# A change to a kernel

A Trainium2 kernel in raw Bass. Each change is traced through the code before it is run; then its result is given, and at the end why.

## The inputs

From the reference program:

~~~python
kernel_name = 'mk_gnn_ffn_d1_gnn_r8_6e23d5'
~~~

The reference program's inputs, by name, type and shape:

~~~text
x: float32 [6250, 256]
src: int32 [100000]
dst: int32 [100000]
edge_attr_256: float32 [100000, 256]
L0_gnn_W1: float32 [512, 256]
L0_gnn_b1: float32 [256]
L0_gnn_W2: float32 [256, 256]
L0_gnn_b2: float32 [256]
L0_gnn_W3: float32 [256, 256]
L0_gnn_b3: float32 [256]
L0_ffn_W_fx: float32 [256, 512]
L0_ffn_b_fx: float32 [512]
L0_ffn_W_x: float32 [256, 512]
L0_ffn_b_x: float32 [512]
L0_ffn_W_slice: float32 [64, 64]
L0_ffn_b_slice: float32 [64]
L0_ffn_W_q: float32 [64, 64]
L0_ffn_W_k: float32 [64, 64]
L0_ffn_W_v: float32 [64, 64]
L0_ffn_W_out: float32 [512, 256]
L0_ffn_b_out: float32 [256]
L0_ffn_temperature: float32 [1, 8, 1, 1]
~~~

## The kernel

This version passes the check below. Parts that the changes do not touch are left out, as marked.

~~~python
from contextlib import ExitStack
import concourse.bass as bass
from concourse import mybir
F32 = mybir.dt.float32
BF16 = mybir.dt.bfloat16
I32 = mybir.dt.int32
U16 = mybir.dt.uint16
ALU = mybir.AluOpType
ACT = mybir.ActivationFunctionType
AX = mybir.AxisListType
P = 128
UNROLL = 4
# ... lines 13 to 26 left out
def past(t, n):
    return not isinstance(t, int) or t >= n
def before(t, n):
    return not isinstance(t, int) or t < n
def sums_ahead(c, groups):
    if isinstance(c, int):
        return 2 * min(c, PAIRED) + CHUNK_GROUPS * max(0, c - PAIRED)
    return c * 2 if groups == 2 else c * CHUNK_GROUPS - 2 * PAIRED
def run_chunks(eng, step, peel_front, last_trip, total, apart=False):
# ... lines 36 to 38 left out
    for lo, hi, groups in loops if apart else [(peel_front, PAIRED // UNROLL, 2)]:
        with eng.Fori(lo, hi) as i:
# ... lines 41 to 44 left out
    with eng.Fori(PAIRED // UNROLL + 1, last_trip) as i:
# ... lines 46 to 49 left out
def run_steps(eng, step, total, peel_front, loop_trips):
    first = peel_front * UNROLL
    for t in range(first):
        step(t, t % UNROLL, t // UNROLL)
    with eng.Fori(peel_front, peel_front + loop_trips) as i:
        for s in range(UNROLL):
            step(i * UNROLL + s, s, i)
    for t in range((peel_front + loop_trips) * UNROLL, total):
        step(t, t % UNROLL, t // UNROLL)
def build(nc, x, dst, edges, w1, b1, w2, b2, w3, b3, w_fx, b_fx, w_x, b_x, w_slice, b_slice,
          w_q, w_k, w_v, w_out, b_out, temperature, out):
    N, F = x.shape
    E = edges.shape[0]
    KF = F // P
    H = temperature.shape[1]
    D, G = w_slice.shape
    S = H * G
    PAIRS = S // P
    TILES = -(-N // P)
# ... lines 69 to 74 left out
    CHUNK_EDGES = CHUNK_GROUPS * GROUP
    FULL_CHUNKS = E // CHUNK_EDGES
    TAIL_GROUPS = GROUPS - FULL_CHUNKS * CHUNK_GROUPS
    EDGE_TRIPS = FULL_CHUNKS // UNROLL
    PAIRED_TRIPS = PAIRED // UNROLL
    FEW = CHUNKS - PAIRED
    ALL_SUMS = 2 * PAIRED + CHUNK_GROUPS * (FULL_CHUNKS - PAIRED) + TAIL_GROUPS
    WIDE = 488
    WIDES = -(-(N + WINDOW) // WIDE)
    AGG = WIDE * WIDES
    CLEAR_A = KF * AGG * 5 // 8
    SCALE = float(D) ** -0.5
# ... lines 87 to 92 stand in the diff
        def sem(name):
            return ctx.enter_context(nc.semaphore(name))
        x_sb = sb("x_sb", [P, TILES, F])
        big = sb("big", [P, KF * AGG + KF * NPAD])
        agg = big[:, 0:KF * AGG].rearrange("p (h n) -> p h n", h=KF)
        h1x = big[:, KF * AGG:].rearrange("p (h n) -> p h n", h=KF)
# ... lines 99 to 102 left out
        ring_mem = sb("ring_mem", [P, UNROLL * CHUNK_GROUPS * ROWS_PER_PART * F])
# ... lines 104 to 107 left out
        h1_t = part(0, 1024).rearrange("p (m n) -> p m n", m=KF)
        h2_t = part(1024, 1024).rearrange("p (m n) -> p m n", m=KF)
        wfx_sb = part(2048, 1024).rearrange("p (k n) -> p k n", k=KF)
        wout_sb = part(3072, 1024).rearrange("p (j n) -> p j n", j=PAIRS)
        bout_bc = part(4096, 256)
        wqkv = part(4352, 384).rearrange("p (w n) -> p w n", w=3)
# ... lines 114 to 119 stand in the diff
        den = part(1024, 256)
        raw = part(1280, 256)
        tok = part(1536, 256)
        k_t = part(1792, 256)
        ones = part(7936, P // 2)
        att_mx = part(8000, 4)
# ... lines 126 to 131 left out
        stage = soft
# ... lines 133 to 136 left out
        wc = side[:, 0:1024].rearrange("p (k n) -> p k n", k=KF)
        c_bc = side[:, 1024:1536]
        w1b_sb = side[:, 1536:2048].rearrange("p (k n) -> p k n", k=KF)
        m_blk = side[:, 2048:3072].rearrange("p (j n) -> p j n", j=PAIRS)
        halves = side[:, 2048:3072].bitcast(U16).rearrange("p (b h n) -> p b h n", b=2, h=2)
# ... lines 142 to 144 left out
        xn = sb("xn", [P, UNROLL, F])
        xo = xn
        vw = xn[:, :, :]
        ln_t = sb("ln_t", [P, KF, 2 * P])
        w1a_sb = sb("w1a_sb", [P, KF, F])
# ... lines 150 to 158 left out
        ident = sb("ident", [P, P])
        iota_w = sb("iota_w", [P, WINDOW])
        rel = sb("rel", [P, CHUNKS, SUBTILES])
        base_i = xn[:, 2:4, :].rearrange("p b f -> p (b f)").bitcast(I32)
# ... lines 163 to 172 left out
        row_ok = sb("row_ok", [P, 1])
# ... lines 174 to 184 left out
        mx = sb("mx", [P, UNROLL, H])
        sm = sb("sm", [P, UNROLL, H])
        rc = sb("rc", [P, UNROLL, H])
# ... lines 188 to 193 left out
        ps = ctx.enter_context(nc.psum_tensor("ps", [P, 8, 512], F32))
# ... lines 195 to 226 left out
        h1x_ready = sem("h1x_ready")
        wx_ready = sem("wx_ready")
# ... lines 229 to 238 left out
        l2_psum = sem("l2_psum")
        h2_ready = sem("h2_ready")
        l3_psum = sem("l3_psum")
        x2_ready = sem("x2_ready")
# ... lines 243 to 246 left out
        rstd2_ready = sem("rstd2_ready")
        fold_v = sem("fold_v")
# ... lines 249 to 252 left out
        logits_ready = sem("logits_ready")
        biased = sem("biased")
        max_ready = sem("max_ready")
        shifted = sem("shifted")
        exp_ready = sem("exp_ready")
        total_ready = sem("total_ready")
        recip_ready = sem("recip_ready")
        sw_ready = sem("sw_ready")
        xn_used = sem("xn_used")
        split_ready = sem("split_ready")
        turned = [sem(f"turned{b}") for b in range(2)]
        sw_summed = sem("sw_summed")
# ... lines 265 to 268 left out
        att_clear = sem("att_clear")
# ... lines 270 to 277 left out
        def words(v):
            return v.bitcast(U16).rearrange("p (n h) -> p h n", h=2)
# ... lines 280 to 282 left out
        def _(sp):
            def chunk_rows(c, groups):
                rows = edges[bass.ds(c * CHUNK_EDGES, CHUNK_EDGES), :]
# ... lines 286 to 303 left out
            def chunk(c, s, i, groups):
# ... lines 305 to 332 left out
            sp.dma_start(w1b_sb, w1[F:2 * F, :].rearrange("(k p) n -> p k n", p=P)).then_inc(w1b_in, 16)
            for k in range(KF):
                sp.dma_start(wx[k], w_x[k * P:(k + 1) * P, :]).then_inc(fold_in, 16)
            sp.dma_start(b3_bc, b3.rearrange("(a n) -> a n", a=1).broadcast_to([P, F])).then_inc(b3_in, 16)
            sp.dma_start(bx_col, b_x.rearrange("(j p) -> p j", p=P), allow_slow_non_contiguous=True).then_inc(fold_in, 16)
            sp.dma_start(bsl_bc, b_slice.rearrange("(a g) -> a g", a=1).broadcast_to([P, G])).then_inc(fold_in, 16)
# ... lines 339 to 341 left out
            for hh in range(2):
                sp.dma_start(blk_s[hh * D:(hh + 1) * D, hh * G:(hh + 1) * G], w_slice).then_inc(fold_in, 16)
# ... lines 344 to 381 left out
            sp.dma_start(bout_bc, b_out.rearrange("(a n) -> a n", a=1).broadcast_to([P, F])).then_inc(late_in, 16)
# ... lines 383 to 387 left out
            def turn_tile(t, s, i):
                sp.wait_ge(split_ready, t + 1)
                sp.dma_start_transpose(sw_t[:, bass.ds(t, 1), :, :].rearrange("p t h (j n) -> p (t h j) n", n=P),
                                       halves[:, s % 2].rearrange("p h n -> p (h n)")).then_inc(turned[s % 2], 16)
            run_steps(sp, turn_tile, TILES, 1, MLP_CHUNKS - 1)
            def store(t, s, i):
# ... lines 394 to 397 left out
                elif isinstance(t, int) and t == TILES - 1:
                    sp.wait_ge(y_ready, TILES)
                    sp.dma_start(out[t * P:N, :], o_sb[0:LAST_ROWS, s, :]).then_inc(y_out[0], 16)
            run_steps(sp, store, TILES, 0, MLP_CHUNKS)
            sp.wait_ge(y_out[0], 16 * (MLP_CHUNKS + 1))
            sp.wait_ge(y_out[1], 16 * MLP_CHUNKS)
        @block.gpsimd
        def _(pool):
            pool.memset(zero[:, :], 0.0).then_inc(agg_clear, 1)
            pool.memset(dst_few[0:FEW, TAIL_GROUPS * GROUP:CHUNK_EDGES], 0).then_inc(dst_clear, 1)
            pool.memset(ident[:, :], 0.0).then_inc(consts, 1)
            pool.wait_ge(consts, 1)
            pool.affine_select(out=ident[:, :], in_=ident[:, :], compare_op=ALU.not_equal, fill=1.0, base=0,
# ... lines 411 to 422 left out
            def rstd(mv, dest, n, ready, tiles_ready, step_sem, done, count):
                pool.wait_ge(ready, tiles_ready)
                pool.tensor_tensor(var_e[:, 0:n], mv, eps[:, 0:n], ALU.add).then_inc(step_sem, 1)
                pool.wait_ge(step_sem, count)
                pool.tensor_tensor(dest, var_e[:, 0:n], half[:, 0:n], ALU.pow).then_inc(done, 1)
            def ln_pair(i, n):
                pool.wait_ge(mv1_ready, i * 2 + n)
                if past(i, 1):
                    pool.wait_ge(xn1_ready, i * 2)
                pool.tensor_tensor(var_e[:, 0:n], mv1[:, 0:n, 1], eps[:, 0:n], ALU.add)
                pool.tensor_tensor(shift1[:, 0:n], mv1[:, 0:n, 0], minus[:, 0:n], ALU.mult).then_inc(var1_ready, 1)
# ... lines 434 to 436 left out
                pool.tensor_tensor(shift1[:, 0:n], shift1[:, 0:n], rstd1[:, 0:n], ALU.mult).then_inc(rstd1_ready, 1)
            ln_pair(0, 2)
            with pool.Fori(1, EDGE_TRIPS) as i:
                ln_pair(i, 2)
            ln_pair(EDGE_TRIPS, 1)
# ... lines 442 to 445 left out
            def add_b3(i, n):
                pool.tensor_tensor(tiles_of(i * 4, n), tiles_of(i * 4, n),
                                   b3_bc.unsqueeze(1).broadcast_to([P, n, F]), ALU.add).then_inc(xb3_ready, 1)
            def rstd_chunk(i, n):
                rstd(mv4[:, 0:n, 1], rstd2[:, bass.ds(i * 4, n)], n, mv2_ready, i * 4 + n, var2_ready,
                     rstd2_ready, i + 1)
            add_b3(0, 4)
            add_b3(1, 4)
# ... lines 454 to 484 stand in the diff
            for blk in (q_blk, v_blk, a_blk):
                pool.memset(blk, 0.0).then_inc(att_clear, 1)
            pool.wait_ge(late_in, 16 * 10)
            pool.wait_ge(att_t, 11)
            def residual(t, s, i):
                if past(t, UNROLL):
                    pool.wait_ge(y_ready, t - UNROLL + 1)
                pool.tensor_tensor(xo[:, s, :], x_sb[:, bass.ds(t, 1), :].rearrange("p a f -> p (a f)"),
                                   bout_bc, ALU.add).then_inc(xo_ready, 1)
            run_steps(pool, residual, TILES, 1, MLP_CHUNKS - 1)
        @block.scalar
        def _(act):
            act.dma_start(w1a_sb[:, :, :], w1[0:F, :].rearrange("(k p) n -> p k n", p=P)).then_inc(mlp_in, 16)
# ... lines 498 to 500 left out
            act.activation(big[:, 0:CLEAR_A], zero[:, 0:1].broadcast_to([P, CLEAR_A]), ACT.Copy).then_inc(agg_clear, 1)
            act.wait_ge(mlp_in, 16 * 3)
            def norm_rows(i, n):
                act.wait_ge(rstd1_ready, i + 1)
                for a in range(n):
                    act.activation(xn[:, a, :], x_sb[:, bass.ds(i * 2 + a, 1), :].rearrange("p a f -> p (a f)"),
                                   ACT.Identity, bias=shift1[:, a:a + 1], scale=rstd1[:, a:a + 1]).then_inc(xn1_ready, 1)
            def copy_ln_t(i, n, bank):
                act.wait_ge(ln_tp, i + 1)
                act.activation(ln_t[:, :, 0:n * P], ps[:, bank, :].rearrange("p (k c) -> p k c", k=KF)[:, :, 0:n * P],
                               ACT.Copy).then_inc(ln_t_ready, 1)
            def copy_h1x(i, n, m, bank):
                act.wait_ge(h1x_psum, i * 2 + (m + 1))
                act.activation(h1x[:, m, bass.ds(i * 2 * P, n * P)], ps[:, bank, m * 256:m * 256 + n * P],
                               ACT.Identity, bias=b1_sb[:, m:m + 1]).then_inc(h1x_ready, 1)
            def evacuate(c, s, i, groups):
                cols = groups // 2 * F
                act.wait_ge(win_psum, c + 1)
                act.activation(win_sb[:, s % 2, 0:cols], ps[:, SUM_BANKS[s % 2], 0:cols], ACT.Copy).then_inc(win_ready, 1)
                if past(c, UNROLL):
# ... lines 521 to 527 left out
            run_chunks(act, evacuate, 1, EDGE_TRIPS, CHUNKS)
            norm_rows(EDGE_TRIPS, 1)
            copy_h1x(EDGE_TRIPS - 1, 2, 0, 5)
            copy_h1x(EDGE_TRIPS - 1, 2, 1, 4)
            act.wait_ge(fold_t, 1)
            for k in range(KF):
                act.activation(wx_t[:, k].rearrange("p j n -> p (j n)"), ps[:, k, :], ACT.Copy).then_inc(wx_ready, 1)
# ... lines 535 to 568 stand in the diff
            act.wait_ge(xn_used, TILES)
            act.activation(s_t[:, 1, :], ps[:, 5, :], ACT.Copy).then_inc(att_a, 1)
            act.wait_ge(biased, TILES)
            for b in range(2):
                act.wait_ge(turned[b], 16 * 2)
            merge_early(0)
            merge_early(1)
            act.wait_ge(att_clear, 4)
            act.wait_ge(att_p, 1)
            act.activation(q_blk[0:D, :, 0:G], ps[0:D, 0, 0:PAIRS * G].rearrange("p (j g) -> p j g", j=PAIRS),
                           ACT.Copy, scale=SCALE).then_inc(att_a, 1)
            act.wait_ge(att_p, 3)
            for hh in range(2):
                act.activation(v_blk[hh * D:(hh + 1) * D, :, hh * G:(hh + 1) * G],
                               ps[hh * D:(hh + 1) * D, 7, 0:PAIRS * G].rearrange("p (j g) -> p j g", j=PAIRS),
                               ACT.Copy).then_inc(att_a, 1)
            act.wait_ge(att_v, 11)
            act.activation(att, att, ACT.Exp).then_inc(att_a, 1)
            for b in range(2):
                act.wait_ge(att_t, 5 + b)
                act.activation(vw[:, 2 * b:2 * b + 2, :], ps[:, 4 + b, :].rearrange("p (j f) -> p j f", f=F),
                               ACT.Copy).then_inc(att_a, 1)
# ... lines 591 to 593 left out
            for j in (1, 3):
                act.wait_ge(att_t, 8 + j)
                act.activation(m_blk[:, j, :], ps[:, M_BANKS[j], 0:F], ACT.Copy, scale=att_rc[:, j:j + 1]).then_inc(att_a, 1)
            merge_early(2)
            merge_early(3)
            def stage_step(t, s, i):
                if not past(t, UNROLL):
                    return
                if past(t, 2 * UNROLL):
                    act.wait_ge(y_psum, t - UNROLL + 1)
                act.activation(words(stage[:, s, :]), sw_t[:, bass.ds(t, 1)].rearrange("p t h n -> p (t h) n"),
                               ACT.Copy).then_inc(staged, 1)
            act.wait_ge(att_t, 11)
            run_steps(act, stage_step, TILES, 2, MLP_CHUNKS - 2)
        @block.vector
        def _(dve):
# ... lines 610 to 614 left out
            def one_hot(c, b):
                where = rel[:, bass.ds(c, 1), :].rearrange("p c t -> p (c t)")
                shape = [P, SUBTILES, WINDOW]
                dve.tensor_tensor(hot[:, b], iota_w[:, :].unsqueeze(1).broadcast_to(shape),
                                  where.unsqueeze(2).broadcast_to(shape), ALU.is_equal).then_inc(hot_ready, 1)
            def relative(rows, base, ids, to):
                n = base.shape[1]
                of = ids[0:rows, :].rearrange("c (g e) -> c g e", g=n)
                dve.wait_ge(prep_v, then(dve.tensor_reduce(base, of, AX.X, ALU.min)))
                dve.wait_ge(prep_v, then(dve.tensor_scalar(base, base, 0.0, float(N), ALU.max, ALU.min)))
                for g in range(n):
                    made = then(dve.tensor_scalar(to[0:rows, :].rearrange("c (g e) -> c g e", g=n)[:, g, :], of[:, g, :],
                                                  base[:, g:g + 1], None, ALU.subtract))
                return made
            def into_table(c0, n, bank):
# ... lines 630 to 638 left out
            dve.tensor_scalar(row_ok[:, :], row_no[:, :], float(LAST_ROWS), None, ALU.is_lt).then_inc(groups_added, CREDIT)
# ... lines 640 to 658 left out
            def far_flag():
                dve.wait_ge(prep_t, 3)
                dve.wait_ge(prep_v, then(dve.tensor_reduce(far_col[0:1, 0:1], ps[0:1, 5, 0:P], AX.X, ALU.max)))
# ... lines 662 to 674 left out
            def chunk(c, s, i, groups):
# ... lines 676 to 680 left out
                if s == 0:
                    n_regs = min(UNROLL, CHUNKS - c) * groups if isinstance(c, int) else UNROLL * groups
# ... lines 683 to 685 left out
                for g in range(groups if before(c, FULL_CHUNKS) else TAIL_GROUPS):
                    dve.wait_ge(groups_added, sums_ahead(c, groups) + (CREDIT + g))
                    win = agg[:, :, bass.ds(base_of[s * groups + g], WINDOW)]
                    pair = ps[:, TURN_BANKS[s], (g // 2) * F:(g // 2 + 1) * F].rearrange("p (h n) -> p h n", h=KF)
                    dve.tensor_tensor(win, win, pair[:, :, (g % 2) * WINDOW:(g % 2 + 1) * WINDOW],
                                      ALU.add).then_inc(groups_added, 1)
                if isinstance(c, int) and c == UNROLL + 1:
                    far_flag()
                if before(c, FULL_CHUNKS - 1):
# ... lines 695 to 700 left out
                if isinstance(c, int) and c == FULL_CHUNKS - 2:
                    dve.wait_ge(x_tail_in, 16)
                    norm_stats(EDGE_TRIPS, 0)
                    dve.wait_ge(rstd1_ready, EDGE_TRIPS)
                    norm_sums(EDGE_TRIPS, 1)
            run_chunks(dve, chunk, 2, EDGE_TRIPS - 1, CHUNKS)
            with dve.If(far_reg[0] > 0):
                dve.wait_ge(groups_added, CREDIT + ALL_SUMS)
                dve.wait_ge(fold_t, 1)
                for n in range(512 // WINDOW):
                    dve.tensor_scalar(g_iota[:, n * WINDOW:(n + 1) * WINDOW], iota_w[:, :], float(n * WINDOW), None,
                                      ALU.add).then_inc(gen_v, 1)
# ... lines 713 to 715 left out
                def far_chunk(c, steps):
# ... lines 717 to 719 left out
                    dve.tensor_scalar(g_cov, rel[:, bass.ds(c, 1), :].rearrange("p c t -> p (c t)"),
                                      float(WINDOW), float(4 * AGG), ALU.is_lt, ALU.mult).then_inc(gen_v, 1)
                    dve.wait_ge(gen_v, ahead + 2)
                    dve.tensor_tensor(g_abs, g_abs, g_cov, ALU.add).then_inc(gen_v, 1)
                    for half_of, tiles in enumerate(steps):
                        for w in range(WIDES):
# ... lines 726 to 734 left out
                            last = dve.tensor_tensor(view, view, ps[:, 0:2, 0:WIDE], ALU.add)
                            last.then_inc(groups_added, 1)
                            dve.wait_ge(groups_added, c * (2 * WIDES) + (CREDIT + ALL_SUMS + turn + 1))
                    dve.memset(g_cov, 0.0).then_inc(gen_group, 1)
                with dve.Fori(0, FULL_CHUNKS) as c:
                    far_chunk(c, [range(0, UNROLL), range(UNROLL, SUBTILES)])
                far_chunk(FULL_CHUNKS, [range(0, UNROLL), range(UNROLL, UNROLL + ROWS_PER_PART)])
            def add_h1(i, cols, bank=0):
# ... lines 743 to 756 stand in the diff
                    dve.bn_stats(bn6[:, a, :], x_sb[:, bass.ds(i * 4 + a, 1), :].rearrange("p a f -> p (a f)")
                                 ).then_inc(bn2_done, 1)
                dve.wait_ge(bn2_done, i * 4 + n)
                dve.tensor_copy(carrier[:, :], bn6[:, 0, 0:1])
                for a in range(n):
                    dve.bn_aggr(mv4[:, a, :], bn6[:, a, :]).then_inc(mv2_ready, 1)
                dve.wait_ge(mv2_ready, i * 4 + n)
                dve.tensor_copy(mean2[:, bass.ds(i * 4, n)], mv4[:, 0:n, 0]).then_inc(mean2_ready, 1)
            def heads(v):
                return v.rearrange("p (h g) -> p h g", h=H)
            folded = [0]
            def fold_step(ins):
                ins.then_inc(fold_v, 1)
# ... lines 770 to 772 left out
            dve.wait_ge(fold_v, fold_step(dve.tensor_scalar(inv_temp, temp_bc, 0.1, 5.0, ALU.max, ALU.min)))
            fold_step(dve.reciprocal(inv_temp, inv_temp))
            fold_step(dve.tensor_copy(bx_rep, bx_col.unsqueeze(2).broadcast_to([P, PAIRS, P])))
            inv_all = inv_temp.unsqueeze(2).broadcast_to([P, H, G])
            dve.wait_ge(h1x_ready, 2 * EDGE_TRIPS)
            add_h1(0, 4 * P, bank=2)
            dve.wait_ge(l2_psum, 1)
            add_h1(1, 4 * P)
            dve.wait_ge(fold_t, 2)
            for k in range(KF):
                fold_step(dve.tensor_tensor(heads(wc[:, k, :]), heads(ps[:, 6 + k, :]), inv_all, ALU.mult))
            residual(0, 4)
            add_h1(2, 4 * P)
            dve.wait_ge(fold_t, 3)
            dve.wait_ge(fold_v, fold_step(dve.tensor_tensor(heads(c_bc), heads(ps[:, 6, :]),
# ... lines 788 to 839 stand in the diff
                n_att[0] += 1
                return n_att[0]
            def by_pair(v):
                return v.rearrange("p (j g) -> p j g", j=PAIRS)
            dve.wait_ge(s_half, 1)
# ... lines 845 to 847 left out
            att_step(dve.tensor_scalar(den, ps[:, 0, 0:PAIRS * G], EPS_NORM, None, ALU.add))
            n_raw = att_step(dve.tensor_tensor(by_pair(raw), by_pair(ps[:, 0, 0:PAIRS * G]),
                                               bfx_col.unsqueeze(2).broadcast_to([P, PAIRS, G]), ALU.mult))
            dve.wait_ge(att_v, n_raw)
            att_step(dve.reciprocal(den, den))
            for k in range(KF):
                dve.wait_ge(att_t, 2 + k)
                n = att_step(dve.tensor_tensor(raw, ps[:, 1 + k, 0:PAIRS * G], raw, ALU.add))
                dve.wait_ge(att_v, n)
            att_step(dve.tensor_tensor(tok, raw, den, ALU.mult))
            dve.wait_ge(att_clear, 4)
            dve.wait_ge(att_p, 1)
            att_step(dve.tensor_scalar(q_blk[D:P, :, G:P], by_pair(ps[D:P, 0, 0:PAIRS * G]), SCALE, None, ALU.mult))
            dve.wait_ge(att_p, 2)
            att_step(dve.tensor_copy(k_t, ps[:, 3, 0:PAIRS * G]))
            dve.wait_ge(att_t, 4)
            scores = by_pair(ps[:, 2, 0:PAIRS * G])
            n = att_step(dve.tensor_reduce(att_mx, scores, AX.X, ALU.max))
            dve.wait_ge(att_v, n)
            att_step(dve.tensor_tensor(by_pair(att), scores, att_mx.unsqueeze(2).broadcast_to([P, PAIRS, G]),
                                       ALU.subtract))
            dve.wait_ge(att_a, 5)
            n_sum = att_step(dve.tensor_reduce(att_sm, by_pair(att), AX.X, ALU.add))
            dve.wait_ge(att_t, 7)
            turned_att = ps[0:G, 6, :].rearrange("p (j n) -> p j n", j=PAIRS)
            for hh in (1, 0):
                att_step(dve.tensor_copy(a_blk[hh * G:(hh + 1) * G, :, hh * G:(hh + 1) * G],
                                         turned_att[:, :, hh * G:(hh + 1) * G]))
            dve.wait_ge(att_v, n_sum)
            n = att_step(dve.reciprocal(att_rc, att_sm))
# ... lines 878 to 880 left out
            for j in (0, 2):
                dve.wait_ge(att_t, 8 + j)
                att_step(dve.tensor_scalar(m_blk[:, j, :], ps[:, M_BANKS[j], 0:F], att_rc[:, j:j + 1], None, ALU.mult))
            def finish(t, s, i):
                dve.wait_ge(y_psum, t + 1)
                dve.wait_ge(xo_ready, t + 1)
                if past(t, UNROLL):
                    dve.wait_ge(y_out[s // 2], i * 16)
                dve.tensor_tensor(o_sb[:, s, :], ps[:, s, 0:F], xo[:, s, :], ALU.add).then_inc(y_ready, 1)
            run_steps(dve, finish, TILES, 1, MLP_CHUNKS - 1)
        @block.tensor
        def _(pe):
            mm = nc.tensor.matmul
            tr = nc.tensor.transpose
            pe.wait_ge(consts, 6)
            def keep_busy(times, blocks, bank):
                for _ in range(times):
                    mm(ps[:, bank, 0:blocks * P].rearrange("p (a n) -> p a n", n=P), lhsT=ident[:, :],
                       rhs=ident[:, :].unsqueeze(1).broadcast_to([P, blocks, P]), start=True, stop=True)
            def into_columns(rows, groups, of, bank):
                by_tile = of[0:rows, :].rearrange("c (g p k) -> c g k p", g=groups, p=P)
# ... lines 902 to 915 left out
            def far_row():
                tr(ps[0:1, 5, 0:P], far_one[:, 0:1], ident[:, :]).then_inc(prep_t, 1)
# ... lines 918 to 922 left out
            def window_sums(c, s, i, groups):
                pe.wait_ge(hot_ready, c + 1)
                pe.wait_ge(edge_in[s], i * 16 + (16 if before(c, FULL_CHUNKS) else 32))
# ... lines 926 to 940 left out
            def turn(c, s, groups):
# ... lines 942 to 944 left out
                for pair in range(groups // 2):
                    for h in range(KF):
                        cols = slice(pair * F + h * P, pair * F + (h + 1) * P)
                        last = tr(ps[:, TURN_BANKS[s], cols], win_sb[:, s % 2, cols], ident[:, :])
                last.then_inc(sums_ready, 1)
            def chunk(c, s, i, groups):
# ... lines 951 to 953 left out
                if past(c, UNROLL):
                    if isinstance(c, int) and c == UNROLL + 1:
                        pe.wait_ge(prep_v, 20)
                        pe.wait_ge(mlp_in, 16 * 3)
                    if isinstance(c, int) and c == UNROLL + 3:
# ... lines 959 to 961 left out
                    else:
                        first_layer_x(i - 1, 2, 0)
                        first_layer_x(i - 1, 2, 1, bank=4)
                turn(c - 1, s - 1, groups)
                turn(c, s, groups)
                if isinstance(c, int) and c == 3:
                    rest_of_table()
                if isinstance(c, int) and c == UNROLL + 1:
                    far_row()
                if isinstance(c, int) and c == UNROLL + 3:
                    pe.wait_ge(prep_v, 22)
                    far_reg.append(pe.value_load(far_i[0:1, 0:1], min_val=0, max_val=1))
            def ln_transposes(i, n, bank=4):
                pe.wait_ge(xn1_ready, i * 2 + n)
                for a in range(n):
                    for k in range(KF):
                        last = tr(ps[:, bank, k * 256 + a * P:k * 256 + (a + 1) * P], xn[:, a, k * P:(k + 1) * P],
                                  ident[:, :])
                last.then_inc(ln_tp, 1)
            def first_layer_x(i, n, m, bank=5):
                if m == 0:
                    pe.wait_ge(ln_t_ready, i + 1)
                for k in range(KF):
                    last = mm(ps[:, bank, m * 256:m * 256 + n * P], lhsT=w1a_sb[:, k, m * P:(m + 1) * P],
                              rhs=ln_t[:, k, 0:n * P], start=(k == 0), stop=(k == KF - 1))
                last.then_inc(h1x_psum, 1)
            run_chunks(pe, chunk, 2, EDGE_TRIPS, CHUNKS)
            first_layer_x(EDGE_TRIPS - 1, 2, 0)
            first_layer_x(EDGE_TRIPS - 1, 2, 1, bank=4)
            def fold_transposes():
                pe.wait_ge(fold_in, 16 * 7)
                pe.wait_ge(win_ready, CHUNKS)
                for k in range(KF):
                    for j in range(PAIRS):
                        last = tr(ps[:, k, j * P:(j + 1) * P], wx[k][:, j * P:(j + 1) * P], ident[:, :])
# ... lines 997 to 999 left out
            ln_transposes(EDGE_TRIPS, 1, bank=7)
            def far_chunk(c, steps):
                for half_of, tiles in enumerate(steps):
                    parts = P if len(tiles) == UNROLL else LAST_PARTS
                    pe.wait_ge(gen_e_in, c * 16 + (16 if len(steps[1]) == UNROLL else 32))
                    for w in range(WIDES):
                        made = half_of * WIDES * UNROLL + (w + 1) * len(tiles)
                        pe.wait_ge(gen_hot, c * (2 * WIDES * UNROLL) + made)
                        for h in range(KF):
                            for t in tiles:
                                last = mm(ps[:, h, 0:WIDE], lhsT=ring8[0:parts, 0, t, h * P:(h + 1) * P],
                                          rhs=g_hot[0:parts, t % UNROLL, 0:WIDE], start=(t == tiles[0]),
# ... lines 1012 to 1017 stand in the diff
                pe.wait_ge(gen_group, CHUNKS + 1)
            pe.wait_ge(groups_added, CREDIT + ALL_SUMS)
            def layer1(i, cols, bank=0):
                for m in range(KF):
                    for k in range(KF):
                        last = mm(ps[:, bank + m, 0:cols], lhsT=w1b_sb[:, k, m * P:(m + 1) * P],
                                  rhs=agg[:, k, bass.ds(i * 4 * P, cols)], start=(k == 0), stop=(k == KF - 1))
                last.then_inc(l1_psum, 1)
            def layer2(i, cols, halves):
                pe.wait_ge(h1_ready, i + 1)
                for m in range(KF):
                    for k in range(KF):
# ... lines 1030 to 1042 stand in the diff
            l2_banks = [ps[:, 2 + m, :] for m in range(KF)]
            pe.wait_ge(w1b_in, 16)
            layer1(0, 4 * P, bank=2)
            for m in range(KF):
                first_layer_x(EDGE_TRIPS, 1, m, bank=5 + m)
            pe.wait_ge(wx_ready, KF)
            layer1(1, 4 * P)
            pe.wait_ge(w23_in, 32)
            layer2(0, 4 * P, l2_banks)
            pe.wait_ge(h1x_ready, 2 * (EDGE_TRIPS + 1))
            for j in range(PAIRS):
                for k in range(KF):
                    last = mm(ps[:, 6 + k, j * P:(j + 1) * P], lhsT=wx_t[:, k, j, :], rhs=blk_s, start=True, stop=True)
            last.then_inc(fold_t, 1)
            layer3(0, 4)
            layer2(1, 4 * P, l2_banks)
            layer1(2, 4 * P)
            pe.wait_ge(fold_v, 5)
            for j in range(PAIRS):
# ... lines 1062 to 1083 stand in the diff
                    elif isinstance(t, int) and t == TILES + 2:
                        last.then_inc(s_half, 1)
                if past(t, 3):
                    pe.wait_ge(sw_ready, t - 2)
                    token_sums(0)
                    if not (isinstance(t, int) and t == TILES - 1):
                        token_sums(1)
                if before(t, TILES):
# ... lines 1092 to 1111 stand in the diff
            by_head = sw_sum.rearrange("p (j h g) -> p h j g", j=PAIRS, h=2)
            for hh in range(2):
                last = mm(ps[hh * D:(hh + 1) * D, 0, 0:PAIRS * G].rearrange("p (j g) -> p j g", j=PAIRS),
                          lhsT=ones, rhs=by_head[:, hh], start=True, stop=True)
            last.then_inc(att_t, 1)
            for k in range(KF):
# ... lines 1118 to 1121 left out
                for j in range(PAIRS):
                    for hh in range(2):
                        cols = slice((2 * j + hh) * G, (2 * j + hh + 1) * G)
                        last = mm(ps[hh * D:(hh + 1) * D, 1 + k, j * G:(j + 1) * G], lhsT=wfx_sb[:, k, cols],
                                  rhs=s_t[:, k, cols], start=True, stop=True)
                last.then_inc(att_t, 1)
            pe.wait_ge(att_v, 7)
            for n, bank in enumerate((0, 3, 7)):
                mm(ps[:, bank, 0:PAIRS * G], lhsT=wqkv[:, n, :], rhs=tok, start=True, stop=True).then_inc(att_p, 1)
            pe.wait_ge(att_a, 2)
            pe.wait_ge(att_v, 9)
            for j in range(PAIRS):
                last = mm(ps[:, 2, j * G:(j + 1) * G], lhsT=q_blk[:, j, :], rhs=k_t[:, j * G:(j + 1) * G],
# ... lines 1135 to 1137 left out
            for j in range(PAIRS):
                last = mm(ps[:, 4 + j // 2, (j % 2) * F:(j % 2 + 1) * F], lhsT=v_blk[:, j, :], rhs=wout_sb[:, j, :],
# ... lines 1140 to 1143 left out
            for j in range(PAIRS):
                last = tr(ps[0:G, 6, j * P:(j + 1) * P], att[:, j * G:(j + 1) * G], ident[:, :])
            last.then_inc(att_t, 1)
            pe.wait_ge(att_v, 14)
            for j in range(PAIRS):
                if j % 2 == 0:
                    pe.wait_ge(att_a, 6 + j // 2)
                mm(ps[:, M_BANKS[j], 0:F], lhsT=a_blk[:, j, :], rhs=vw[:, j, :], start=True, stop=True).then_inc(att_t, 1)
            def project(t, s, i):
                pe.wait_ge(staged, t + 1)
                if past(t, UNROLL):
                    pe.wait_ge(y_ready, t - UNROLL + 1)
                for j in range(PAIRS):
                    if isinstance(t, int) and t == 0 and j % 2 == 0:
                        pe.wait_ge(att_v, 16 + j // 2)
                    if isinstance(t, int) and t == 0 and j % 2 == 1:
                        pe.wait_ge(att_a, 8 + j // 2)
                    rows = (stage if past(t, UNROLL) else early)[:, s, j * P:(j + 1) * P]
                    last = mm(ps[:, s, 0:F], lhsT=rows, rhs=m_blk[:, j, :],
                              start=(j == 0), stop=(j == PAIRS - 1))
                last.then_inc(y_psum, 1)
            run_steps(pe, project, TILES, 1, MLP_CHUNKS - 1)
# ... lines 1166 to 1179 left out
~~~

## The check

Each version is built for the chip and then run in the instruction-level simulator with its race detector on. The run must end, and the outputs must be finite and agree with the reference within bounds. A version can fail by a data race, a semaphore race, a deadlock, NaN or inf, wrong values, a read of memory that it has not written, or a refusal by the build. The simulator fills memory that was never written with NaN and refuses most reads of bytes that still belong to an earlier tile.

## Change 1, to the kernel above

~~~diff
--- before.py
+++ after.py
@@ -87,6 +87,7 @@
     assert F == KF * P and P == 2 * G and D == G and S == 512 and AGG >= N + WINDOW
     assert LAST_EDGES % ROWS_PER_PART == 0 and 2 * EDGE_TRIPS == TILES - 1
     MLP_CHUNKS = (TILES - 1) // 4
+    LATE_ROWS = [(0, MLP_CHUNKS - 2, 4), (1, MLP_CHUNKS - 1, 4), (5, MLP_CHUNKS, 1)]
     with ExitStack() as ctx:
         def sb(name, shape, dt=F32):
             return ctx.enter_context(nc.sbuf_tensor(name, shape, dt))
@@ -114,6 +115,8 @@
         bfx_col = part(4736, 4)
         sw_sum = part(4864, 512)
         soft = part(5376, 2048).rearrange("p (b n) -> p b n", b=UNROLL)
+        def weights(s):
+            return soft[:, (s + 2) % UNROLL, :]
         xn_t = part(7424, 512).rearrange("p (b k n) -> p b k n", b=2, k=KF)
         b3_bc = sw_sum[:, 0:F]
         s_t = part(0, 1024).rearrange("p (k n) -> p k n", k=KF)
@@ -454,31 +457,31 @@
             pool.wait_ge(l1_psum, 1)
             pool.memset(wqkv, 0.0).then_inc(late_clear, 1)
             rstd_chunk(0, 4)
-            with pool.Fori(1, MLP_CHUNKS - 1) as i:
+            with pool.Fori(1, MLP_CHUNKS - 2) as i:
                 add_b3(i + 1, 4)
                 pool.wait_ge(rstd2_ready, i)
                 rstd_chunk(i, 4)
+            add_b3(MLP_CHUNKS - 1, 4)
             add_b3(MLP_CHUNKS, 1)
-            pool.wait_ge(rstd2_ready, MLP_CHUNKS - 1)
-            rstd_chunk(MLP_CHUNKS - 1, 4)
             pool.wait_ge(xb3_ready, MLP_CHUNKS + 1)
             pool.memset(sw_sum, 0.0).then_inc(sw_summed, 1)
+            pool.wait_ge(fold_v, 7)
+            pool.memset(ones, 1.0).then_inc(att_clear, 1)
             def soft_step(t, s, i):
                 if before(t, TILES):
                     pool.wait_ge(max_ready, t + 1)
-                    v = soft[:, s, :].rearrange("p (h g) -> p h g", h=H)
+                    v = weights(s).rearrange("p (h g) -> p h g", h=H)
                     pool.tensor_tensor(v, v, mx[:, s, :].unsqueeze(2).broadcast_to([P, H, G]),
                                        ALU.subtract).then_inc(shifted, 1)
-                if isinstance(t, int) and t == 0:
-                    pool.wait_ge(rstd2_ready, MLP_CHUNKS)
-                    rstd_chunk(MLP_CHUNKS, 1)
-                    pool.wait_ge(fold_v, 7)
-                    pool.memset(ones, 1.0).then_inc(att_clear, 1)
+                for at, chunk, n in LATE_ROWS:
+                    if isinstance(t, int) and t == at:
+                        pool.wait_ge(rstd2_ready, chunk)
+                        rstd_chunk(chunk, n)
                 if past(t, 1) and before(t, TILES + 1):
                     pool.wait_ge(sw_ready, t)
                     pool.wait_ge(sw_summed, t)
-                    pool.tensor_tensor(sw_sum, sw_sum, soft[:, (s - 1) % UNROLL, :], ALU.add).then_inc(sw_summed, 1)
-            run_steps(pool, soft_step, TILES + 1, 1, (TILES - 1) // UNROLL - 1)
+                    pool.tensor_tensor(sw_sum, sw_sum, weights(s - 1), ALU.add).then_inc(sw_summed, 1)
+            run_steps(pool, soft_step, TILES + 1, 2, (TILES - 1) // UNROLL - 2)
             pool.wait_ge(xn_used, TILES)
             pool.wait_ge(split_ready, TILES)
             pool.wait_ge(sw_summed, TILES + 1)
@@ -535,34 +538,47 @@
             copy_ln_t(EDGE_TRIPS, 1, 7)
             copy_h1x(EDGE_TRIPS, 1, 0, 5)
             copy_h1x(EDGE_TRIPS, 1, 1, 6)
-            def relus(i, cols, halves):
+            def relu_one(i, cols):
                 act.wait_ge(h1_sum, i + 1)
                 act.activation(h1_t[:, :, 0:cols], h1_t[:, :, 0:cols], ACT.Relu).then_inc(h1_ready, 1)
+            def relu_two(i, cols, halves):
                 act.wait_ge(l2_psum, i + 1)
                 for m in range(KF):
                     act.activation(h2_t[:, m, 0:cols], halves[m], ACT.Relu,
                                    bias=b2_sb[:, m:m + 1]).then_inc(h2_ready, 1)
-            with act.Fori(0, MLP_CHUNKS) as i:
-                relus(i, 4 * P, [ps[:, 2 + m, :] for m in range(KF)])
+            l2_banks = [ps[:, 2 + m, :] for m in range(KF)]
+            with act.Fori(0, MLP_CHUNKS - 1) as i:
+                relu_one(i, 4 * P)
+                relu_two(i, 4 * P, l2_banks)
             def copy_xn_t(t, b):
                 act.wait_ge(tp_ready, t + 1)
-                act.activation(xn_t[:, b], ps[:, 2 + b, 0:2 * P].rearrange("p (k n) -> p k n", k=KF),
+                bank = 7 if isinstance(t, int) and t < 2 else 2 + b
+                act.activation(xn_t[:, b], ps[:, bank, 0:2 * P].rearrange("p (k n) -> p k n", k=KF),
                                ACT.Copy).then_inc(xn_t_ready, 1)
+            def exponents(t, s):
+                act.wait_ge(shifted, t + 1)
+                act.activation(weights(s), weights(s), ACT.Exp).then_inc(exp_ready, 1)
             def soft_step(t, s, i):
                 if past(t, 2):
                     act.wait_ge(sw_ready, t - 1)
                     if past(t, 4):
                         act.wait_ge(turned[s % 2], (i * 2 + s // 2 - 1) * 16)
-                    act.activation(halves[:, s % 2], words(soft[:, (s - 2) % UNROLL, :]), ACT.Copy).then_inc(split_ready, 1)
-                if before(t, TILES - 1):
-                    if past(t, 1):
-                        act.wait_ge(logits_ready, t)
+                    act.activation(halves[:, s % 2], words(weights(s - 2)), ACT.Copy).then_inc(split_ready, 1)
+                if before(t, TILES - 1) and past(t, 2):
+                    act.wait_ge(logits_ready, t)
                     copy_xn_t(t + 1, (s + 1) % 2)
-                if before(t, TILES):
-                    act.wait_ge(shifted, t + 1)
-                    act.activation(soft[:, s, :], soft[:, s, :], ACT.Exp).then_inc(exp_ready, 1)
+                if before(t, TILES) and past(t, 2):
+                    exponents(t, s)
             copy_xn_t(0, 0)
-            relus(MLP_CHUNKS, P, [ps[:, 3, m * P:(m + 1) * P] for m in range(KF)])
+            relu_one(MLP_CHUNKS - 1, 4 * P)
+            copy_xn_t(1, 1)
+            exponents(0, 0)
+            relu_two(MLP_CHUNKS - 1, 4 * P, l2_banks)
+            relu_one(MLP_CHUNKS, P)
+            act.wait_ge(logits_ready, 1)
+            copy_xn_t(2, 0)
+            exponents(1, 1)
+            relu_two(MLP_CHUNKS, P, [ps[:, 3, m * P:(m + 1) * P] for m in range(KF)])
             run_steps(act, soft_step, TILES + 2, 2, (TILES - 1) // UNROLL - 2)
             def merge_early(t):
                 act.activation(words(early[:, t, :]), sw_t[:, t], ACT.Copy).then_inc(staged, 1)
@@ -743,14 +759,15 @@
                 dve.wait_ge(l1_psum, i + 1)
                 dve.tensor_tensor(h1_t[:, :, 0:cols], ps[:, bank:bank + 2, 0:cols], h1x[:, :, bass.ds(i * 4 * P, cols)],
                                   ALU.add).then_inc(h1_sum, 1)
-            def residual(i, n):
+            def residual(i, n, found=None):
+                if found is None:
+                    found = ps[:, 4:6, :].rearrange("p b (t f) -> p (b t) f", f=F)[:, 0:n, :]
                 if past(i, 1):
                     dve.wait_ge(var2_ready, i)
                 dve.wait_ge(xb3_ready, i + 1)
                 dve.wait_ge(l3_psum, i + 1)
                 rows = tiles_of(i * 4, n)
-                dve.tensor_tensor(rows, rows, ps[:, 4:6, :].rearrange("p b (t f) -> p (b t) f", f=F)[:, 0:n, :],
-                                  ALU.add).then_inc(x2_ready, 1)
+                dve.tensor_tensor(rows, rows, found, ALU.add).then_inc(x2_ready, 1)
                 dve.wait_ge(consts, 6)
                 dve.wait_ge(x2_ready, i + 1)
                 for a in range(n):
@@ -788,52 +805,70 @@
                                                             bsl_bc.unsqueeze(1).broadcast_to([P, H, G]), ALU.add)))
             fold_step(dve.tensor_tensor(heads(c_bc), heads(c_bc), inv_all, ALU.mult))
             residual(1, 4)
-            with dve.Fori(2, MLP_CHUNKS - 1) as i:
+            with dve.Fori(2, MLP_CHUNKS - 2) as i:
                 add_h1(i + 1, 4 * P)
                 residual(i, 4)
-            dve.wait_ge(h1x_ready, 2 * (EDGE_TRIPS + 1))
-            add_h1(MLP_CHUNKS, P)
             def normalise(t, s):
                 if past(t, UNROLL):
                     dve.wait_ge(xn_used, t - UNROLL + 1)
                 dve.tensor_scalar(xn[:, s, :], x_sb[:, bass.ds(t, 1), :].rearrange("p a f -> p (a f)"),
                                   mean2[:, bass.ds(t, 1)], rstd2[:, bass.ds(t, 1)], ALU.subtract, ALU.mult
                                   ).then_inc(xn2_ready, 1)
+            def shares(t, s):
+                dve.wait_ge(logits_ready, t + 1)
+                if past(t, UNROLL):
+                    dve.wait_ge(split_ready, t - UNROLL + 1)
+                    dve.wait_ge(xn_used, t - UNROLL + 1)
+                    dve.wait_ge(sw_summed, t - UNROLL + 2)
+                if isinstance(t, int) and t == 2:
+                    dve.wait_ge(l2_psum, MLP_CHUNKS + 1)
+                if isinstance(t, int) and t == 3:
+                    dve.wait_ge(l3_psum, MLP_CHUNKS + 1)
+                bank = 6 if isinstance(t, int) and t < 2 else s % 2
+                dve.tensor_tensor(weights(s), ps[:, bank, :], c_bc, ALU.add).then_inc(biased, 1)
+                dve.wait_ge(biased, t + 1)
+                dve.tensor_reduce(mx[:, s, :], heads(weights(s)), AX.X, ALU.max).then_inc(max_ready, 1)
+            def scaled(t, s):
+                dve.wait_ge(exp_ready, t + 1)
+                dve.tensor_reduce(sm[:, s, :], heads(weights(s)), AX.X, ALU.add).then_inc(total_ready, 1)
+                dve.wait_ge(total_ready, t + 1)
+                dve.reciprocal(rc[:, s, :], sm[:, s, :]).then_inc(recip_ready, 1)
+                dve.wait_ge(recip_ready, t + 1)
+                out, by = heads(weights(s)), rc[:, s, :].unsqueeze(2).broadcast_to([P, H, G])
+                if isinstance(t, int) and t == TILES - 1:
+                    dve.scalar_tensor_tensor(out, out, row_ok[:, 0:1], by, ALU.mult, ALU.mult).then_inc(sw_ready, 1)
+                else:
+                    dve.tensor_tensor(out, out, by, ALU.mult).then_inc(sw_ready, 1)
             def soft_step(t, s, i):
-                if isinstance(t, int) and t == 1:
-                    residual(MLP_CHUNKS, 1)
-                if isinstance(t, int) and t == 3:
-                    dve.wait_ge(rstd2_ready, MLP_CHUNKS + 1)
-                if past(t, 1) and before(t, TILES - 1):
+                if not past(t, 3):
+                    return
+                if before(t, TILES - 1):
                     normalise(t + 1, (s + 1) % UNROLL)
                 if before(t, TILES):
-                    dve.wait_ge(logits_ready, t + 1)
-                    if past(t, UNROLL):
-                        dve.wait_ge(split_ready, t - UNROLL + 1)
-                        dve.wait_ge(xn_used, t - UNROLL + 1)
-                        dve.wait_ge(sw_summed, t - UNROLL + 2)
-                    dve.tensor_tensor(soft[:, s, :], ps[:, s % 2, :], c_bc, ALU.add).then_inc(biased, 1)
-                    dve.wait_ge(biased, t + 1)
-                    dve.tensor_reduce(mx[:, s, :], heads(soft[:, s, :]), AX.X, ALU.max).then_inc(max_ready, 1)
-                if past(t, 1):
-                    r = (s - 1) % UNROLL
-                    dve.wait_ge(exp_ready, t)
-                    dve.tensor_reduce(sm[:, r, :], heads(soft[:, r, :]), AX.X, ALU.add).then_inc(total_ready, 1)
-                    dve.wait_ge(total_ready, t)
-                    dve.reciprocal(rc[:, r, :], sm[:, r, :]).then_inc(recip_ready, 1)
-                    dve.wait_ge(recip_ready, t)
-                    out, by = heads(soft[:, r, :]), rc[:, r, :].unsqueeze(2).broadcast_to([P, H, G])
-                    if isinstance(t, int) and t == TILES:
-                        dve.scalar_tensor_tensor(out, out, row_ok[:, 0:1], by, ALU.mult, ALU.mult).then_inc(sw_ready, 1)
-                    else:
-                        dve.tensor_tensor(out, out, by, ALU.mult).then_inc(sw_ready, 1)
-            dve.wait_ge(rstd2_ready, MLP_CHUNKS - 1)
+                    shares(t, s)
+                scaled(t - 1, (s - 1) % UNROLL)
+                if isinstance(t, int) and t == 5:
+                    residual(MLP_CHUNKS, 1, ps[:, 7:8, 0:F])
+                if isinstance(t, int) and t == 7:
+                    dve.wait_ge(rstd2_ready, MLP_CHUNKS + 1)
+            dve.wait_ge(rstd2_ready, MLP_CHUNKS - 3)
             dve.wait_ge(fold_t, 3)
             normalise(0, 0)
+            add_h1(MLP_CHUNKS - 1, 4 * P)
             normalise(1, 1)
+            dve.wait_ge(fold_v, 7)
+            shares(0, 0)
+            residual(MLP_CHUNKS - 2, 4)
+            scaled(0, 0)
+            dve.wait_ge(h1x_ready, 2 * (EDGE_TRIPS + 1))
+            add_h1(MLP_CHUNKS, P)
+            normalise(2, 2)
+            shares(1, 1)
+            normalise(3, 3)
             residual(MLP_CHUNKS - 1, 4)
-            dve.wait_ge(fold_v, 7)
-            run_steps(dve, soft_step, TILES + 1, 1, (TILES - 1) // UNROLL - 1)
+            shares(2, 2)
+            scaled(1, 1)
+            run_steps(dve, soft_step, TILES + 1, 2, (TILES - 1) // UNROLL - 2)
             n_att = [0]
             def att_step(ins):
                 ins.then_inc(att_v, 1)
@@ -1012,6 +1047,7 @@
                                           stop=(t == tiles[-1]))
                         last.then_inc(gen_sums, 1)
             with pe.If(far_reg[0] > 0):
+                pe.wait_ge(wx_ready, KF)
                 with pe.Fori(0, FULL_CHUNKS) as c:
                     far_chunk(c, [range(0, UNROLL), range(UNROLL, SUBTILES)])
                 far_chunk(FULL_CHUNKS, [range(0, UNROLL), range(UNROLL, UNROLL + ROWS_PER_PART)])
@@ -1030,13 +1066,13 @@
                         last = mm(halves[m], lhsT=w2_sb[:, k, m * P:(m + 1) * P],
                                   rhs=h1_t[:, k, 0:cols], start=(k == 0), stop=(k == KF - 1))
                 last.then_inc(l2_psum, 1)
-            def layer3(i, n):
+            def layer3(i, n, bank=4):
                 pe.wait_ge(h2_ready, i * 2 + 2)
                 if past(i, 1):
                     pe.wait_ge(x2_ready, i)
                 for a in range(n):
                     for k in range(KF):
-                        last = mm(ps[:, 4 + a // 2, (a % 2) * F:(a % 2 + 1) * F],
+                        last = mm(ps[:, bank + a // 2, (a % 2) * F:(a % 2 + 1) * F],
                                   lhsT=h2_t[:, k, a * P:(a + 1) * P], rhs=w3_sb[:, k, :],
                                   start=(k == 0), stop=(k == KF - 1))
                 last.then_inc(l3_psum, 1)
@@ -1062,22 +1098,20 @@
                 last = mm(ps[:, 6, j * P:(j + 1) * P], lhsT=bx_rep[:, j, :], rhs=blk_s, start=True, stop=True)
             last.then_inc(fold_t, 1)
             layer3(1, 4)
-            with pe.Fori(2, MLP_CHUNKS - 1) as i:
+            with pe.Fori(2, MLP_CHUNKS - 2) as i:
                 layer2(i, 4 * P, l2_banks)
                 layer1(i + 1, 4 * P)
                 layer3(i, 4)
-            layer2(MLP_CHUNKS - 1, 4 * P, l2_banks)
-            layer1(MLP_CHUNKS, P)
-            layer3(MLP_CHUNKS - 1, 4)
             def tp_rows(t, s):
                 pe.wait_ge(xn2_ready, t + 1)
+                bank = 7 if isinstance(t, int) and t < 2 else 2 + s % 2
                 for k in range(KF):
-                    last = tr(ps[:, 2 + s % 2, k * P:(k + 1) * P], xn[:, s, k * P:(k + 1) * P], ident[:, :])
+                    last = tr(ps[:, bank, k * P:(k + 1) * P], xn[:, s, k * P:(k + 1) * P], ident[:, :])
                 last.then_inc(tp_ready, 1)
             def soft_step(t, s, i):
                 r = (s - 3) % UNROLL
                 def token_sums(k):
-                    last = mm(ps[:, 4 + k, :], lhsT=xn[:, r, k * P:(k + 1) * P], rhs=soft[:, r, :],
+                    last = mm(ps[:, 4 + k, :], lhsT=xn[:, r, k * P:(k + 1) * P], rhs=weights(r),
                               start=isinstance(t, int) and t == 3, stop=isinstance(t, int) and t == TILES + 2)
                     if k == KF - 1:
                         last.then_inc(xn_used, 1)
@@ -1092,20 +1126,37 @@
                     pe.wait_ge(xn_t_ready, t + 1)
                     if past(t, 2):
                         pe.wait_ge(biased, t - 1)
+                    bank = 6 if isinstance(t, int) and t < 2 else s % 2
+                    if isinstance(t, int) and t == 1:
+                        pe.wait_ge(biased, 1)
                     for k in range(KF):
-                        last = mm(ps[:, s % 2, :], lhsT=xn_t[:, s % 2, k, :], rhs=wc[:, k, :],
+                        last = mm(ps[:, bank, :], lhsT=xn_t[:, s % 2, k, :], rhs=wc[:, k, :],
                                   start=(k == 0), stop=(k == KF - 1))
                     last.then_inc(logits_ready, 1)
                 if isinstance(t, int) and t == TILES - 1:
                     token_sums(1)
-                if isinstance(t, int) and t == 0:
-                    layer3(MLP_CHUNKS, 1)
-                if before(t, TILES - 1):
+                if isinstance(t, int) and t == 2:
+                    layer3(MLP_CHUNKS, 1, bank=7)
+                if before(t, TILES - 1) and past(t, 2):
                     tp_rows(t + 1, (s + 1) % UNROLL)
+            layer2(MLP_CHUNKS - 2, 4 * P, l2_banks)
             tp_rows(0, 0)
+            layer1(MLP_CHUNKS - 1, 4 * P)
+            pe.wait_ge(fold_v, 7)
+            soft_step(0, 0, 0)
+            tp_rows(1, 1)
+            layer3(MLP_CHUNKS - 2, 4)
+            layer2(MLP_CHUNKS - 1, 4 * P, l2_banks)
+            layer1(MLP_CHUNKS, P)
+            soft_step(1, 1, 0)
+            pe.wait_ge(h2_ready, 2 * MLP_CHUNKS)
+            tp_rows(2, 2)
+            layer3(MLP_CHUNKS - 1, 4)
             layer2(MLP_CHUNKS, P, [ps[:, 3, m * P:(m + 1) * P] for m in range(KF)])
-            pe.wait_ge(fold_v, 7)
-            run_steps(pe, soft_step, TILES + 3, 2, (TILES - 1) // UNROLL - 2)
+            def later_step(t, s, i):
+                if past(t, 2):
+                    soft_step(t, s, i)
+            run_steps(pe, later_step, TILES + 3, 2, (TILES - 1) // UNROLL - 2)
             pe.wait_ge(late_in, 16 * 10)
             pe.wait_ge(att_clear, 1)
             pe.wait_ge(sw_summed, TILES + 1)
~~~

### Trace

1. Hunks in order.
 - `LATE_ROWS` lists pool chunks M-2, M-1 and M at steps 0, 1 and 5, with M = `MLP_CHUNKS` and TILES = 4M+1.
 - `weights(s)` rotates `soft` by two slots.
 - Pool: the rstd loop is one trip shorter, `sw_sum` and `ones` memsets move up, and the peel becomes 2.
 - Act: relus are split, with `xn_t`, `exponents` and bank 7 interleaved.
 - DVE: `residual` gets `found`, `shares` and `scaled` are split, and a handwritten prologue covers tiles 0 to 3.
 - PE: a `wx_ready` wait in the far branch, a bank argument for `layer3`, banks 6 and 7 for tiles 0 and 1, and a handwritten prologue.

2. Coverage of indices. Pool rstd: chunk 0, loop 1..M-3, then M-2, M-1, M at t = 0, 1, 5. `run_steps` with peel 2 gives t = 0..7 as ints, then i = 2..M-1, then t = TILES-1 and TILES. DVE `add_h1`: loop to M-2, then M-1 and M. `residual`: loop to M-3, then M-2, M-1, and M at t=5. `normalise`: 0..3 by hand, then t+1 from t=3 gives 4..TILES-1. `shares`: 0, 1, 2, then 3..TILES-1. `scaled`: 0, 1, then t-1 = 2..TILES-1. PE logits: 0 and 1 by hand, then 2 on. Each item occurs once; `scaled(TILES-1)` gets an int, so the `row_ok` form is kept.

3. Does the PE prologue find its inputs? After the loop `layer2(M-2)` waits `h1_ready` M-1, from act's loop trip M-2. `tp_rows(0,0)` waits `xn2_ready` 1; DVE reaches `normalise(0,0)` after `residual(M-3)`, whose `l3_psum` M-2 is already issued. `layer1(M-1)` overwrites banks 0 and 1; `h1_ready` M-1 shows `add_h1(M-2)` has read them. `soft_step(0)` needs `xn_t_ready` 1, from `copy_xn_t(0, 0)`, placed right after act's loop. No circle there.

4. Next part. DVE: `add_h1(M-1)` waits `l1_psum` M, after `layer2(M-2)` in PE order. Matmuls complete in program order, as the Trainium skill's TensorE page states, so `h1_t` is free. Act `relu_one(M-1)` follows, then `copy_xn_t(1, 1)` waits `tp_ready` 2. PE `tp_rows(1,1)` comes after logits 0, and DVE `normalise(1, 1)` waits nothing else. DVE `shares(0, 0)` gives `max_ready` 1, pool subtracts, act `exponents(0, 0)` follows, then `relu_two(M-1)`.

5. Could pool's late rstd at t=0 starve the rest? After `shifted` 1 it waits `rstd2_ready` M-2 (chunks 0..M-3 done) and `mv2_ready` 4(M-1), from `residual(M-2)`. That residual waits `var2_ready` M-2, `xb3_ready` M-1 and `l3_psum` M-1. `layer3(M-2)` needs `h2_ready` 2M-2, from act's loop, and `x2_ready` M-2. All precede it, so `scaled(0, 0)` then runs on `exp_ready` 1.

6. Continuing: `layer2(M-1)` waits `h1_ready` M, `layer1(M)` follows, and logits 1 wait `xn_t_ready` 2 and `biased` 1. DVE `add_h1(M, P)` takes `l1_psum` M+1, then `normalise(2, 2)` and `shares(1, 1)`. PE waits `h2_ready` 2M before `tp_rows(2, 2)`, which writes bank 2 only after `relu_two(M-1)` read it. `layer3(M-1)` waits `x2_ready` M-1. DVE `residual(M-1)` waits `var2_ready` M-1, raised by pool at t=0, and `l3_psum` M. Neither depends on pool t=1. Closed.

7. `layer2(M)` goes to bank 3 after `h1_ready` M+1. Act's order is `relu_one(M)`, `logits_ready` 1, `copy_xn_t(2, 0)`, `exponents(1, 1)`, `relu_two(M)`. `exponents(1)` needs `shifted` 2; pool t=1 raises it before its wait for `residual(M-1)`. DVE `shares(2, 2)` waits logits 3 and `l2_psum` M+1. PE t=2 writes logits 2 into bank 0 before `layer3(M)`, so logits 3 does not wait for act's later work. `scaled(1, 1)` needs only `exponents(1)`. No deadlock.

8. PSUM collisions. Bank 7: the fold product read is covered by `pe.wait_ge(fold_v, 5)`; `tp_rows(1)` follows `xn_t_ready` 1 through logits 0; `layer3(M, bank=7)` follows `xn_t_ready` 3. Bank 6: `fold_v` 7 before logits 0, `biased` 1 before logits 1. Bank 0 at t=2 follows `h1_ready` M+1, which proves `add_h1(M)` has read it. Bank 3: `tp_rows(3)` comes after `layer3(M)` waited `h2_ready` 2M+2, so `relu_two(M)` is through. Banks 4 and 5: token sums open at t=3, and `layer3(M)` has waited `x2_ready` M, so `residual(M-1)` has left them. `residual(M)` reads bank 7, `ps[:, 7:8, 0:F]`, shape [P,1,F], matching its one-tile rows.

9. First loop-style step, t=3. DVE `normalise(4, 0)` waits `xn_used` 1: PE step 3 runs token sums on `sw_ready` 1. `shares(3)` waits `l3_psum` M+1, passed in PE step 2. Its logits need `xn_t_ready` 4, from act t=2: `sw_ready` 1, split, `logits_ready` 2, copy tile 3 on `tp_ready` 4. PE `tp_rows(3)` precedes. A middle step t: `sw_summed` t-2 comes from pool step t-3 and `split_ready` t-3 from act step t-2; both earlier. At the end the counts are unchanged: `sw_summed` TILES+1, `xn_used` TILES.

10. Are weights slots consistent? DVE, pool, act and PE all use `weights`, and `(s - 1)`, `(s - 2)` and `r` map through the same modulus. Reuse after four tiles is guarded by the three waits in `shares`. The waits on `l2_psum` M+1 for slot 0 and `l3_psum` M+1 for slot 1 look like protection of weights living under `soft`; the alias lines are left out. Slots 2 and 3 are first written after `fold_v` 7, when the fold operands are spent. Whether other data lie there cannot be read from the printed lines.

11. rstd and mean readers. DVE waits `rstd2_ready` M-3 first: tiles 0..3 are safe if M is at least 4. `residual(M-1)` waiting `var2_ready` M-1 further implies `rstd2_ready` M-2, because pool waits that before its chunk; `residual(M)` at t=5 implies M-1, and t=7 waits M+1. So `normalise` 4..8 need chunks 1 and 2, covered even at M=4. `mean2` is written by DVE several waited instructions earlier.

12. Remaining overlaps. `var_e` reuse waits `rstd2_ready` chunk; `mv4` reuse waits `var2_ready`. `h2_t`: `relu_two(M)` waits `l2_psum` M+1, which follows `layer3(M-1)`. `xn_t[0]` is rewritten after `logits_ready` 1. `sw_sum` covers `b3_bc`, and the memset still waits `xb3_ready` M+1. Split data start at act t=2, after `relu_two(M)`, so `h1x` and `agg` are spent by then. The far branch's `wx_ready` wait is raised by act with no dependence on that branch.

13. Weighing: no wait lacks its increment, and every moved bank has a closing wait. The riskiest access is tile 0 and 1 weights and logits produced while the MLP still runs; `fold_v` 7, `biased` 1 and the `l2_psum`/`l3_psum` waits close what is visible. The remaining doubt is hidden aliasing of `soft` slots 2 and 3. The forecast is a pass.

Verdict before the run: it passes the check (chance of passing: 82 in 100).

### Result

The version passed the check. It also gave the right result on a Trainium2 chip.

## Why change 1 passed

A near version deadlocked:

~~~text
DeadlockException: Deadlock detected!
simulate(): machine quiescent with 9 timeline(s) still parked — deadlock:
  The program has branches, so an instruction said to be still to come may never run.
  Core 0: DVE is stuck at I-3249 (EventSemaphore, just before kernel.py:893): att_clear (Sem178) is 3 and must be >= 4. Everything found on this core that adds to it has run; PL I-694 (Memset, kernel.py:487) is the last in program order.
  Core 0: ACT is stuck at I-1110 (EventSemaphore, just before kernel.py:592): att_clear (Sem178) is 3 and must be >= 4. Everything found on this core that adds to it has run; PL I-694 (Memset, kernel.py:487) is the last in program order.
[cut]
~~~

From that version to this one:

~~~diff
--- before.py
+++ after.py
@@ -466,4 +466,6 @@
             pool.wait_ge(xb3_ready, MLP_CHUNKS + 1)
             pool.memset(sw_sum, 0.0).then_inc(sw_summed, 1)
+            pool.wait_ge(fold_v, 7)
+            pool.memset(ones, 1.0).then_inc(att_clear, 1)
             def soft_step(t, s, i):
                 if before(t, TILES):
@@ -1046,4 +1048,5 @@
                         last.then_inc(gen_sums, 1)
             with pe.If(far_reg[0] > 0):
+                pe.wait_ge(wx_ready, KF)
                 with pe.Fori(0, FULL_CHUNKS) as c:
                     far_chunk(c, [range(0, UNROLL), range(UNROLL, SUBTILES)])
~~~

The rule, from the code and the message: every wait on a semaphore needs enough increments in the whole program to reach its count. Act and DVE both run `wait_ge(att_clear, 4)`. The printed increments are one from `pool.memset(ones, 1.0).then_inc(att_clear, 1)` and three from `for blk in (q_blk, v_blk, a_blk)`, which make exactly four.

Change 1 takes the `ones` memset out of pool's `soft_step` and puts it back before that function, after `pool.wait_ge(fold_v, 7)`. Lost in that move, it leaves three. The near version lacks those two lines. It also lacks `pe.wait_ge(wx_ready, KF)` in the far branch, a wait that adds nothing to `att_clear`. Its message agrees: `att_clear` "is 3 and must be >= 4", with "Everything found on this core that adds to it has run", for both DVE and ACT.

The place also matters. PE waits only for `att_clear` 1 before its matmul with `lhsT=ones`; the `ones` memset stands ahead of the three block memsets in pool's code. Without it, a block memset would meet that wait and nothing printed would have filled `ones`; the cut message does not report that effect. The `fold_v` wait cannot close a circle: DVE makes its fold steps before `residual(1, 4)`, with no wait on pool's later work. It likely keeps `ones` off fold operands stored there; the alias lines are left out.

The trace in hindsight. The forecast was right. Steps 3 to 9 carried it, walking the interleaved prologue without meeting a circle, and their counts recompute: for example `mv2_ready` 4(M-1) at pool's t=0 and `sw_summed` t-2 from pool step t-3. The gap is `att_clear`: step 1 mentions that the `ones` memset moves, but no step adds one and three against the waits for 4, so "no wait lacks its increment" in step 13 was asserted for the semaphore that broke the near version. Steps 10 and 12 leaned on left-out aliases: what lies under `soft`, and what shares memory with `h1x` and `agg`. The pass settles the doubt about slots 2 and 3 for the check's inputs, and the chip result was right as well.

To carry over. When a change moves an instruction that also increments a semaphore, recount all increments of that semaphore against every wait on it, and check that the first increment still comes from the write which the smallest wait is meant to cover.
